# A change to a kernel

A Trainium2 kernel in raw Bass. Each change is traced through the code before it is run; then its result is given, and at the end why.

## The inputs

From the reference program:

~~~python
kernel_name = 'mk_gnn_resnorm_d1_gnn_r32_c59dbb'
_drawn_inputs = setup_inputs
def setup_inputs(seed: int=0):
    np.random.seed(seed)
    _w = jnp.asarray
    def _rec_inputs():
        import jax
        import jax.numpy as jnp
        _gk = jax.random.key(seed)
        x = -0.0003713 + 1 * jax.random.normal(jax.random.fold_in(_gk, 1), (3125, 256), jnp.float32)
        src = jax.random.randint(jax.random.fold_in(_gk, 2), (50000,), 0, 3125, jnp.int32)
        dst = jax.random.randint(jax.random.fold_in(_gk, 3), (50000,), 0, 3125, jnp.int32)
        _o = jnp.argsort(dst, stable=True)
        src = src[_o]
        dst = dst[_o]
        edge_type_8 = jax.random.randint(jax.random.fold_in(_gk, 12), (50000,), 0, 8, jnp.int32)
        return (x, src, dst, edge_type_8)
    x, src, dst, edge_type_8 = _rec_inputs()
    def _L0_gnn_setup():
        import jax, jax.numpy as jnp
        import numpy as np
        N, E = (50000, 25000)
        IN = HID = OUT = 256
        K = 3
        def _gcn_norm(edge_index, num_nodes):
            row, col = (edge_index[0], edge_index[1])
            deg = jax.ops.segment_sum(jnp.ones((edge_index.shape[1],), jnp.float32), col, num_segments=num_nodes)
            dis = jnp.where(deg > 0, jax.lax.rsqrt(jnp.maximum(deg, 1.0)), 0.0)
            return dis[row] * dis[col]
        def _tagconv(x, src, dst, norm, W, b):
            out = x @ W[0]
            h = x
            for k in range(1, K + 1):
                msg = norm[:, None] * h[src]
                h = jax.ops.segment_sum(msg, dst, num_segments=x.shape[0])
                out = out + h @ W[k]
            return out + b
        key = jax.random.key(seed)
        ks = jax.random.split(key, 9)
        s = 0.02
        return {'x': jax.random.normal(ks[0], (N, IN), dtype=jnp.float32), 'edge_index': jax.random.randint(ks[1], (2, E), 0, N, dtype=jnp.int32), 'edge_type': jax.random.randint(ks[2], (E,), 0, 8, dtype=jnp.int32), 'W1': jax.random.normal(ks[3], (K + 1, IN, HID), dtype=jnp.float32) * s, 'b1': jnp.zeros((HID,), dtype=jnp.float32), 'W2': jax.random.normal(ks[4], (K + 1, HID, HID), dtype=jnp.float32) * s, 'b2': jnp.zeros((HID,), dtype=jnp.float32), 'W3': jax.random.normal(ks[5], (K + 1, HID, OUT), dtype=jnp.float32) * s, 'b3': jnp.zeros((OUT,), dtype=jnp.float32)}
    _L0_gnn_all = _L0_gnn_setup()
    _L0_gnn_in = {k: v for k, v in _L0_gnn_all.items() if k in ('W1', 'b1', 'W2', 'b2', 'W3', 'b3')}
    del _L0_gnn_all
    return {'x': x, 'src': src, 'dst': dst, 'edge_type_8': edge_type_8, 'L0_gnn_W1': _L0_gnn_in['W1'], 'L0_gnn_b1': _L0_gnn_in['b1'], 'L0_gnn_W2': _L0_gnn_in['W2'], 'L0_gnn_b2': _L0_gnn_in['b2'], 'L0_gnn_W3': _L0_gnn_in['W3'], 'L0_gnn_b3': _L0_gnn_in['b3']}
def setup_inputs(seed=0):
    import zlib
    import numpy as np
    out = dict(_drawn_inputs(seed))
    spreads = {'L0_gnn_b1': (0.0, 0.544), 'L0_gnn_b2': (0.0, 0.1), 'L0_gnn_b3': (0.0, 0.1)}
    factors = {'L0_gnn_W1': 3.608}
    for name, (base, spread) in spreads.items():
        noise = np.random.default_rng([zlib.crc32(name.encode()), seed]).standard_normal(out[name].shape)
        drawn = base * np.exp(spread * noise) if base else spread * noise
        out[name] = jnp.asarray(drawn.astype(out[name].dtype))
    for name, factor in factors.items():
        out[name] = (out[name] * factor).astype(out[name].dtype)
    return out
~~~

## The kernel

This version passes the check below. Parts that the changes do not touch are left out, as marked.

~~~python
from contextlib import ExitStack
import concourse.bass as bass
from concourse import mybir
P = 128
N = 3125
E = 50000
F = 256
NT = 25
NP = NT * P
TAIL = N - (NT - 1) * P
EVEN = TAIL // 16 * 16
WIN = 128
GRAN = 16
GD = 5
GS = 4
# ... lines 16 to 22 left out
NTB = -(-N // GD) - BT
# ... lines 24 to 26 left out
TC = TAILAT - BT * GD
NQ = 3
QW = 5
QK = -(-BH // P)
HALF = 64
GH = 32
GV = 5
PG = 2
PW = PG * GV
PF = PW - 1
NPAIR = -(-(N - ND) // (PG * GH))
NE = NPAIR * PW
NR = NE + NTB
# ... lines 40 to 46 left out
SGW = 18
# ... lines 48 to 50 left out
HP = 125
# ... lines 52 to 54 left out
QB = 2 * QW + 1
MID = (GD - 1) / 2
VALID = MID * MID + 0.5
KEYS = NT * GD
BV = 8
NB = -(-NW // BV)
NO = 3
CST = 22
SPREAD = 17
RULED = 24
OUTSIDE = 4096.0
LONGER = {2: 5, 5: 10, 8: 15, 12: 20, 15: 25, 18: 30}
# ... lines 67 to 80 stand in the diff
VL = 2
RB = 4
SC = 64.0
SV = 16.0
EPS = 1e-5
XC = (0, 4, 8, 12, 17, 21, 25)
# ... lines 87 to 100 left out
I32 = mybir.dt.int32
# ... lines 102 to 111 left out
def schedule():
    out = [("P", 0, 3, t) for t in range(NT)]
    for L in range(3):
        for k in (2, 1, 0):
            done, at, turned, fresh = [], 0, 0, []
            steps = FIRST if (L, k) == (0, 2) else LONGER if (L, k) in LONG else LAST if (L, k) == (2, 0) else STEPS
            for i, t in enumerate(dense(L, k)):
# ... lines 119 to 123 left out
                    out += [("S", 0, k, tile_of(st)) for st in sequence(L, k)[at:steps.get(i, at)] if st % GV == 0]
                out.append(("P", L, k, t))
                if k == 0 and L < 2:
# ... lines 127 to 129 left out
                    turned = len(done)
# ... lines 131 to 134 left out
                        out.append(("P", L, k, tile_of(s)))
# ... lines 136 to 164 left out
    before = hops[:hops.index((L, k))]
    return NGA * len(before) + PF * sum(hop in LONG for hop in before)
def ring(sched):
    slots, use, before = list(range(NFIRST)), {}, {}
    out = {}
    for L, k, s in (it[1:] for it in sched if it[0] == "G"):
# ... lines 171 to 179 left out
def general_path(nc, x, edges, Ws, bb, vd, out, A8, bank, cst, dg, w, g, lnb, identf, onesf, S, s_msg):
# ... lines 181 to 226 left out
    def deg_pe(e, i, n0):
        e.wait_ge(S["s_lp"], i + n0 + 1)
        e.matmul(DG[:, 0:NT], oh[:, 0:P], oh[:, P:P + NT], start=False, stop=False,
                 skip_group_check=True).then_inc(S["s_ld"], 1)
# ... lines 231 to 244 left out
    def turned(t):
        for c in range(2):
            op("pe", lambda e, c=c: e.transpose(bank[6][:, c * P:(c + 1) * P], gt[:, c * P:(c + 1) * P],
                                                identf[:, :]))
        op("dve", lambda e: e.tensor_copy(gTs[:, :, t * P:(t + 1) * P],
                                          bank[6][:, 0:F].rearrange("p (c m) -> p c m", c=2)))
# ... lines 251 to 262 left out
    for L in range(3):
# ... lines 264 to 270 left out
        for k in (2, 1, 0):
            for q in range(NQ):
# ... lines 273 to 290 left out
                def hop_pe(e, i, n0, ms=s_msg[loops[0] - 1], tiles=tiles, accs=accs):
                    e.wait_ge(S["s_lp"], 2 * i + n0 + n0 - NCH + 2)
                    e.wait_ge(ms, i * 16 + 16)
                    for n, t in enumerate(tiles):
                        mm = e.matmul(accs[t], oh[:, n * P:(n + 1) * P], msg, start=False, stop=False,
                                      skip_group_check=True)
                    mm.then_inc(S["s_ld"], 1)
# ... lines 298 to 358 left out
def groups_of(i):
    last = [-1] + [(P * (j + 1) - 1) // GW for j in range(TD)] + [NG - 1]
    return list(range(last[i] + 1, last[i + 1] + 1)) if i < len(DENSE) else []
def trailing(sched, empty, split):
# ... lines 363 to 366 left out
    def ends():
        return [("V",) + it[1:] for it in waiting]
    for it in sched:
# ... lines 370 to 377 left out
        L, k, t = it[1:]
# ... lines 379 to 405 left out
def bass_tag_gnn_layernorm(nc, x, xt, table, heads, edges, Ws, bs, vd, vh, out):
# ... lines 407 to 411 left out
    for it in SCHED:
# ... lines 413 to 430 left out
    for L, k in HOPS:
# ... lines 432 to 436 left out
    with ExitStack() as ctx:
# ... lines 438 to 444 left out
        AT = sb("AT", [P, NT, TC + HALF], F16)
        V = [sb(f"V{i}", [P, NT, 512], F16) for i in range(2)]
        SG = sb("SG", [P, NE, GH], F8)
        KS = sb("KS", [P, NR], I32)
        KD = sb("KD", [P, NR], F16)
        found = sb("found", [4 * NPAIR, 1], F32)
        less = sb("less", [4 * NPAIR, 1], F32)
        per = sb("per", [NR, 8], F32)
        mid = sb("mid", [NR, 2], F32)
        tk = sb("tk", [P, 5, NTB], F32)
        GB = sb("GB", [P, NSLOT, 512], F16)
# ... lines 456 to 458 left out
        identf = sb("identf", [P, P], F32)
# ... lines 460 to 485 left out
        OB = w1[:, 0:NO * P * BV].rearrange("p (r u j v) -> p r u j v", r=NO, u=BV // VL, v=VL)
        iotaB = w1[:, 3072:3072 + P * VL].rearrange("p (j v) -> p j v", v=VL)
        KKb = w1[:, 3328:3328 + QK * P]
        OK = g2[:, 0:NO * KEYS * BV].rearrange("p (r u j v) -> p r u j v", r=NO, u=BV // VL, v=VL)
        KBb = g2[:, 3008:3008 + QK * P]
        v0 = V[0][:, :, :].rearrange("p a b -> p (a b)")
        g1 = gT[:, :, :, :, :].rearrange("p a b c d -> p (a b c d)")
        gb = GB[:, :, :].rearrange("p a b -> p (a b)")
        U2 = HV // VL
        OH = v0[0:HP, 6400:6400 + HV * HALF].rearrange("p (u j v) -> p u j v", u=U2, v=VL)
        OQ = v0[0:HP, 8192:8192 + HV * QB].rearrange("p (u j v) -> p u j v", u=U2, v=VL)
        OG = v0[0:HP, 8704:8704 + HV * 4 * NPAIR].rearrange("p (u j v) -> p u j v", u=U2, v=VL)
        iotaQ = gb[:, 0:QB * VL].rearrange("p (j v) -> p j v", v=VL)
        iotaG = gb[:, 64:64 + 4 * NPAIR * VL].rearrange("p (j v) -> p j v", v=VL)
        rules = gb[0:1, 2048:2048 + 16 * NR].bitcast(F32).rearrange("p (d r) -> p d r", r=NR)
        ruled = gb[0:8, 5632:5632 + 2 * NR].bitcast(F32)
        place = gb[0:NR, 4096:4096 + 2 * P].bitcast(F32)
# ... lines 503 to 509 stand in the diff
        hpf, hqf, hs = (tf[0:HP, 128 + 16 * i:128 + 16 * i + HV // 2].bitcast(F16) for i in range(3))
        upto = tf[0:HALF, 192:192 + QB]
        keys = (tf, g[:, 0:2, :].rearrange("p a b -> p (a b)"))
        bank = [ps(f"pb{i}", [P, 512], F32) for i in range(8)]
        bank_of, free, user = {}, [0, 1, 2, 5, 6], {}
        for e, (L, k, t) in p_of.items():
            few = (L, k) == (0, 2) or (L, k) == (0, 3) and not 10 <= t < 17
            if (L, k) == (0, 3) and t < len(PAIRED):
                b = PAIRED[t]
            elif (L, k, t) == (0, 2, 0) or k < 3 and t not in dense(L, k):
# ... lines 520 to 536 left out
        TB = bank[3:5]
        CB = bank[3]
        BB = bank[5:7]
# ... lines 540 to 543 left out
        S = {n: sem(n) for n in names}
# ... lines 545 to 547 left out
        s_x = [sem(f"s_x{i}") for i in range(len(XC) - 1)]
        s_ol = [sem(f"s_ol{i}") for i in range(RB)]
        s_msg = [sem(f"s_msg{i}") for i in range(9 * NQ)]
        s_gl = [sem(f"s_gl{i}") for i in range(QW + 1)]
# ... lines 552 to 576 left out
        def _(sp):
# ... lines 578 to 580 left out
            def keep(L, k, n):
# ... lines 582 to 584 left out
                if t < NT - 1:
                    sp.dma_start(vh[b][t * P:t * P + P, :], V[b][:, t, :]).then_inc(s_vd[b], 16)
                    return
                sp.dma_start(vh[b][t * P:t * P + HALF, 0:F], V[b][0:HALF, t, 0:F]).then_inc(s_vd[b], 16)
                sp.dma_start(vh[b][t * P:t * P + HALF, F:512], V[b][HALF:P, t, 0:F]).then_inc(s_vd[b], 16)
# ... lines 590 to 621 left out
            sp.dma_start(ruled, rules).then_inc(S["s_rl"], 16)
# ... lines 623 to 658 left out
        def _(pool):
            iota = dict(channel_multiplier=0, allow_small_or_imprecise_dtypes=True)
            pool.memset(ones16[:, :], 1.0).then_inc(S["s_cst"], 1)
            pool.iota(iotaB, pattern=[[1, P], [0, VL]], base=0, **iota).then_inc(S["s_cst"], 1)
            pool.iota(iotaQ, pattern=[[1, QB], [0, VL]], base=0, **iota).then_inc(S["s_cst"], 1)
            pool.memset(gb[0:HALF, 512:512 + 6 * P].bitcast(F32), 1.0).then_inc(S["s_cst"], 1)
            pool.wait_ge(S["s_cst"], 4)
            pool.affine_select(out=m_low, in_=m_low, compare_op=ALU.is_gt, fill=0.0, base=0,
                               pattern=[[1, P]], channel_multiplier=-1).then_inc(S["s_cst"], 1)
            pool.affine_select(out=m_from, in_=m_from, compare_op=ALU.is_ge, fill=0.0, base=0,
                               pattern=[[-1, P]], channel_multiplier=1).then_inc(S["s_cst"], 1)
            pool.affine_select(out=m_past, in_=m_past, compare_op=ALU.is_gt, fill=0.0, base=-HALF,
                               pattern=[[1, P]], channel_multiplier=-1).then_inc(S["s_cst"], 1)
            pool.wait_ge(S["s_cst"], 5)
            pool.affine_select(out=m_low, in_=m_low, compare_op=ALU.is_ge, fill=0.0, base=HALF,
                               pattern=[[-1, P]], channel_multiplier=1).then_inc(S["s_cst"], 1)
            for j, (step, first) in enumerate(((PG * GH, ND), (PG * GH, ND + PG * GH), (PG * GH, ND + GH),
                                               (GD, BT * GD))):
                pool.iota(iotaG[:, NPAIR * j:NPAIR * (j + 1), :], pattern=[[step, NPAIR], [0, VL]], base=first - JZ,
                          **iota).then_inc(S["s_cst"], 1)
            pool.iota(thr[:, 0, :], pattern=[[GD * P, QW]], base=0, channel_multiplier=GD,
                      allow_small_or_imprecise_dtypes=True).then_inc(S["s_cst"], 1)
            pool.memset(identf[:, :], 0.0).then_inc(S["s_cst"], 1)
            pool.wait_ge(S["s_cst"], 14)
            pool.tensor_scalar(thr[:, 1, :], thr[:, 0, :], MID, 0.0, ALU.add, ALU.add).then_inc(S["s_cst"], 1)
            pool.affine_select(out=identf[:, :], in_=identf[:, :], compare_op=ALU.not_equal, fill=1.0, base=0,
                               pattern=[[-1, P]], channel_multiplier=1).then_inc(S["s_cst"], 1)
            pool.iota(thS[:, :], pattern=[[-2, GD + 1]], base=GD, **iota).then_inc(S["s_cst"], 1)
# ... lines 687 to 693 left out
            pool.memset(onesf[:, :], 1.0).then_inc(S["s_cst"], 1)
# ... lines 695 to 698 left out
            pool.memset(mine, 0.0).then_inc(S["s_pc"], 1)
# ... lines 700 to 714 left out
            pool.iota(rules[:, 3, NE:NR], pattern=[[GD, NTB]], base=BT * GD, **iota).then_inc(S["s_pc"], 1)
# ... lines 716 to 726 left out
            for n, many in enumerate((float(E), 0.0, 17.0, float(E))):
                pool.memset(want[:, n:n + 1], many).then_inc(S["s_cst"], 1)
            steps5 = 0
            def done5(ins):
                nonlocal steps5
                steps5 += 1
                ins.then_inc(S["s_ps5"], 1)
                pool.wait_ge(S["s_ps5"], steps5)
            def factors():
                pool.wait_ge(S["s_dg"], 4)
                pool.wait_ge(S["s_c0"], 1)
                pool.tensor_scalar(cst[:, 1, :], cst[:, 0, :], SC, 0.0, ALU.mult, ALU.add).then_inc(S["s_cs"], 1)
                pool.tensor_scalar(cst[:, 7, :], dg[:, 7, :], 0.5 / SX, 0.0, ALU.mult, ALU.add).then_inc(S["s_sm"], 1)
                pool.tensor_scalar(cst[:, 3, :], dg[:, 5, :], 2.0 / SV, 0.0, ALU.mult, ALU.add).then_inc(S["s_cs"], 1)
                pool.tensor_scalar(cst[:, 4, :], dg[:, 5, :], 2.0 / (SV * SC), 0.0, ALU.mult,
                                   ALU.add).then_inc(S["s_cs"], 1)
                pool.memset(AT[:, :, TC + TAIL:TC + HALF], 0.0).then_inc(S["s_at0"], 1)
            def fetch_edges():
                pool.wait_ge(S["s_cp5"], 2)
# ... lines 746 to 752 stand in the diff
                pool.wait_ge(S["s_pc"], RULED + 1)
                done5(pool.tensor_scalar(mid[:, 1:2], mid[:, 0:1], per[:, 1:2], per[:, 7:8], ALU.mult, ALU.add))
                done5(pool.tensor_scalar(place, place, per[:, 2:3], mid[:, 1:2], ALU.mult, ALU.add))
                done5(pool.tensor_scalar(place, place, -1.0, 0.0, ALU.max, ALU.min))
                done5(pool.tensor_scalar(place, place, OUTSIDE, per[:, 3:4], ALU.mult, ALU.subtract))
# ... lines 758 to 765 stand in the diff
                pool.wait_ge(S["s_a2"], t + 1)
                if t >= RB:
                    pool.wait_ge(S["s_v"], t - RB + 1)
                pool.tensor_scalar(t1[0:r, t % RB, :], V[0][0:r, t, 0:F], SC, 0.0, ALU.mult,
                                   ALU.add).then_inc(S["s_hs64"], 1)
            pool.wait_ge(S["s_dg"], 3)
# ... lines 772 to 791 stand in the diff
                was = None
                for st in (it[3] for it in SCHED if it[:3] == ("G", L, k)):
                    for d, p in fetches(st):
                        slot, _, before = RING[fetched(L, k) + d]
                        if before not in (None, was):
                            name, count = free_of[before]
                            pool.wait_ge(S[name], count)
                        was = before
                        pool.indirect_dma_start(GB[:, slot, :], None, vh[vbuf[(L, k + 1)]][:, :],
# ... lines 801 to 804 left out
        def _(act):
            act.wait_ge(S["s_cst"], 1)
            act.activation(lnb[:, 0, 0:1], ones16[:, 0:1], ACT.Sign)
            act.wait_ge(S["s_w"], 16)
            act.activation(Whl[:, 0, :, 3, 0:F], W3, ACT.Copy, scale=SW).then_inc(S["s_whi"], 1)
            def x_high(c):
# ... lines 811 to 818 stand in the diff
                act.wait_ge(s_xl[u % RB], 16 * (u // RB + 1))
                act.activation(high, xr[:, u % RB, :], ACT.Copy, scale=SV).then_inc(S["s_wi"], 1)
                act.wait_ge(S["s_wi"], 2 * u + 1)
                if u >= 2:
                    act.wait_ge(S["s_wq"], u - 1)
                act.activation(scratch, high, ACT.Copy, scale=SC).then_inc(S["s_wi"], 1)
            def scale_start(k, t):
                act.wait_ge(S["s_pj"], s_no[(0, k, t)] + 1)
                acc = PB[pe_no[(0, k, t)]][:, 0:512 if t < NT - 1 else F]
                act.activation(acc, acc, ACT.Copy, scale=cst[:, 7, t:t + 1]).then_inc(S["s_pm"], 1)
# ... lines 829 to 832 left out
            act.wait_ge(S["s_cst"], 17)
# ... lines 834 to 839 left out
            act.wait_ge(S["s_cst"], 18)
            act.activation(lnb[:, 1, 0:2], onesf[:, :], ACT.Sqrt)
            act.wait_ge(S["s_gc"], 1)
            act.wait_ge(S["s_pc"], 3)
            act.activation(found[:, :], bank[5][0:4 * NPAIR, 0:1], ACT.Relu, bias=less[:, :]).then_inc(S["s_cp5"], 1)
            act.wait_ge(S["s_dg"], 1)
            act.activation(dg[:, 2, :], dg[:, 1, :], ACT.Sqrt).then_inc(S["s_sq"], 1)
            def kept(c):
                act.wait_ge(S["s_kt"], c + 1)
                act.activation(KBb[:, KQ * P * c:KQ * P * (c + 1)], TB[1][:, 0:KQ * P], ACT.Copy).then_inc(S["s_ka"], 1)
            kept(0)
            def columns(gi):
                n = min(GS, NW - gi * GS)
                act.wait_ge(S["s_vis"], gi + 1)
                z, at = (A8, gi * GW) if gi * GW < NC else (AT, gi * GW - NC)
                to = z[:, :, at:at + n * GD]
                act.activation(to.rearrange("p a (g w) -> p a g w", w=GD),
                               BB[gi % 2][:, 0:n * KEYS].rearrange("p (g a w) -> p a g w", a=NT, w=GD),
                               ACT.Copy, saturate=False).then_inc(S["s_ev"], 1)
            def last_rows(i):
                act.wait_ge(S["s_ev"], groups_of(i)[-1] + 1)
                if i == TD:
                    act.wait_ge(S["s_at0"], 1)
                    act.activation(AT[HALF:P, NT - 1, :], AT[0:HALF, NT - 1, :], ACT.Copy,
                                   scale=1.0 / SC).then_inc(S["s_at"], 1)
                    return
                act.activation(A8[HALF:P, NT - 1, i * P:(i + 1) * P], A8[0:HALF, NT - 1, i * P:(i + 1) * P], ACT.Copy,
                               scale=1.0 / SC, saturate=False).then_inc(S["s_at"], 1)
            def scaled(ms):
                act.wait_ge(S["s_nr"], turn(ms[0]) + 1)
                for m in ms:
                    ln = lnb[0:rows(order[(2, 0)][m]), spot(m), :]
                    y = g[0:rows(order[(2, 0)][m]), m % RB, :]
# ... lines 873 to 897 stand in the diff
                    continue
                if it[0] == "B":
                    if it[1] > max(max(gs) for gs in BEHIND_V.values()):
# ... lines 901 to 906 left out
                if it[0] == "T":
# ... lines 908 to 912 left out
                    act.activation(gT[:, t, :, 0, :], TB[j % 2][:, 0:F].rearrange("p (c m) -> p c m", c=2),
                                   ACT.Copy, scale=1.0 / SC).then_inc(S["s_th"], 1)
# ... lines 915 to 917 left out
                if (L, k) == (0, 3):
                    if what == "V":
                        act.wait_ge(S["s_ps"], (t | 1 if t < len(PAIRED) else t) + 1)
# ... lines 921 to 925 left out
                if what == "V":
# ... lines 927 to 935 left out
                    if k == 1 and L < 2 and n < 8:
                        act.wait_ge(S["s_vis"], NG)
                        act.wait_ge(S["s_s5"], 2 + -(-NE // SGW))
# ... lines 939 to 952 left out
                act.activation(t1[0:r, e % RB, :], lo, ACT.Copy, scale=sc).then_inc(S["s_a1"], 1)
                if k == 0 and by_queue(L + 1, t) and L < 2:
                    n = n_of[(L, k, t)]
                    act.wait_ge(S["s_yg"], x_no[(L + 1, t)] + 1)
                    act.activation(split[n % 2][:, :, 0, :], g[:, n % 2, :].rearrange("p (c m) -> p c m", c=2),
                                   ACT.Copy, scale=1.0 / SC).then_inc(S["s_yh"], 1)
# ... lines 959 to 977 left out
        def _(pe):
            def emptied(was):
                if was[1] > 0:
                    pe.wait_ge(S["s_v"], v_no[was] + 1)
# ... lines 982 to 989 stand in the diff
                    pe.wait_ge(S["s_ev"], gi - 1)
                for k in range(min(GS, NW - gi * GS)):
                    vis = GS * gi + k
                    b = vis // BV
                    if k == 0 or vis % BV == 0:
                        pe.wait_ge(S["s_ob"], 2 * b + 2)
                    mm = pe.matmul(BB[gi % 2][:, k * KEYS:(k + 1) * KEYS], OB[:, b % NO, vis % BV // VL, :, vis % VL],
                                   OK[:, b % NO, vis % BV // VL, :, vis % VL], start=(k == 0), stop=True, skip_group_check=True)
                mm.then_inc(S["s_vis"], 1)
            pe.wait_ge(S["s_cst"], 1)
            for i in range(HN):
                pe.wait_ge(S["s_oh"], 2 + (i >= 2 * (U2 // 2)))
                mm = pe.matmul(bank[0][0:HALF, 0:QB], OH[:, i // VL, :, i % VL], OQ[:, i // VL, :, i % VL],
                               start=(i == 0), stop=(i == HN - 1), skip_group_check=True)
            mm.then_inc(S["s_cnt"], 1)
            pe.wait_ge(S["s_cst"], 8)
            pe.wait_ge(S["s_up"], 1)
            for n, (m, a) in enumerate(((m_low, 1), (m_from, 0), (m_past, 2))):
                mm = pe.matmul(bank[7][:, 0:QW], m, upto[:, a:a + 2 * QW - 1:2], start=(n == 0), stop=(n == 2),
                               skip_group_check=True)
            mm.then_inc(S["s_cnt"], 1)
            pe.wait_ge(S["s_og"], 1)
            for i in range(HN):
                mm = pe.matmul(bank[5][0:4 * NPAIR, 0:1], OG[:, i // VL, :, i % VL], ones16[0:HP, 0:1], start=(i == 0),
                               stop=(i == HN - 1), skip_group_check=True)
            mm.then_inc(S["s_gc"], 1)
            def first_projection(t):
                e = pe_no[(0, 3, t)]
                if e in user and t >= len(PAIRED):
                    emptied(p_of[user[e]])
                if bank_of[e] > 4 and t >= len(PAIRED):
                    pe.wait_ge(S["s_ev"], len(groups_of(0)))
                pe.wait_ge(S["s_xd"], next(c for c in range(len(XC)) if t < XC[c]))
                acc = first_acc(t)
                r = P if t < NT - 1 else HALF
                for c in range(2):
                    for half, part in ((0, slice(0, F)), (0, slice(F, 512)), (1, slice(0, F))):
                        mm = pe.matmul(acc, gT[:, t, c, half, 0:r], Whl[:, 0, c, 3, part],
                                       start=(c == 0 and half == 0 and part.start == 0),
                                       stop=(c == 1 and half == 1), skip_group_check=True)
                mm.then_inc(S["s_ps"], 1)
            pe.wait_ge(S["s_wl"], 1)
            for t in range(6):
                first_projection(t)
            pe.wait_ge(S["s_pl5"], 2)
            pe.wait_ge(S["s_dw"], 3)
            for b in range(GD):
                for i in range(GD):
                    at = P * b - i + GD - 1
                    mm = pe.matmul(bank[7][:, b:b + GD * (QW - 1) + 1:GD], places[:, at:at + P], dgh[:, :, i],
                                   start=(b == 0 and i == 0), stop=(i == GD - 1), skip_group_check=True)
# ... lines 1041 to 1069 stand in the diff
                for m in range(2):
                    mm = pe.transpose(TB[1][:, m * P:m * P + NR], wf[0:NR, m * P:(m + 1) * P],
                                      identf[0:NR, 0:NR])
                mm.then_inc(S["s_t5"], 1)
            def tail(L, k, acc):
                t, at = NT - 1, (NT - 1) * P
                hi, lo = acc[0:HALF, 0:F], acc[HALF:P, 0:F]
                for c in range(2):
                    pe.matmul(hi, gT[:, t, c, 0, 0:HALF], Whl[:, L % 2, c, k, 0:F], start=(c == 0),
                              stop=(k == 3 and c == 1), skip_group_check=True)
                    pe.matmul(lo, gT[:, t, c, 0, 0:HALF], Whl[:, L % 2, c, k, F:512], start=(c == 0), stop=False,
                              skip_group_check=True)
                for c in range(2):
                    mm = pe.matmul(lo, gT[:, t, c, 1, 0:HALF], Whl[:, L % 2, c, k, 0:F], start=False,
                                   stop=(k == 3 and c == 1), skip_group_check=True)
                return mm
            def project(L, k, t, acc):
                for c in range(2):
                    pe.matmul(acc[:, :], gT[:, t, c, 0, :], Whl[:, L % 2, c, k, :], start=(c == 0), stop=False,
                              skip_group_check=True)
                    mm = pe.matmul(acc[:, F:512], gT[:, t, c, 1, :], Whl[:, L % 2, c, k, 0:F], start=False,
                                   stop=(k == 3 and c == 1), skip_group_check=True)
                return mm
            def started(k, t):
                e = pe_no[(0, k, t)]
                acc = PB[e]
# ... lines 1096 to 1102 stand in the diff
                r, high, low = (P, acc[:, :], slice(0, 512)) if t < NT - 1 else (HALF, acc[0:HALF, 0:F], slice(0, F))
                for c in range(2):
                    pe.matmul(high, gT[:, t, c, 0, 0:r], Whl[:, 0, c, k, low], start=(c == 0), stop=False,
                              skip_group_check=True)
                    if t == NT - 1:
                        pe.matmul(acc[HALF:P, 0:F], gT[:, t, c, 0, 0:r], Whl[:, 0, c, k, F:512], start=(c == 0),
                                  stop=False, skip_group_check=True)
                for c in range(2):
# ... lines 1111 to 1116 stand in the diff
                acc = bank[7]
                if st % GV == 0 and L == 0:
                    pe.wait_ge(S["s_pm"], s_no[(L, k, t)] + 1)
                elif st % GV == 0:
                    emptied(p_of[user[e]])
# ... lines 1122 to 1125 left out
                for j, (d, p) in enumerate(multiplied(st)):
                    if (L, k) == (0, 2):
                        pe.wait_ge(S["s_s5"], 3 + p // SGW)
                    slot, use, _ = RING[fetched(L, k) + d]
                    pe.wait_ge(s_gb[slot], 16 * use)
                    if t == NT - 1:
                        for m in range(2):
                            at = HALF * m + GH * j
                            mm = pe.matmul(acc[at:at + GH, 0:F], SG[:, p, :], GB[:, slot, F * m:F * (m + 1)],
                                           start=False, stop=last_step(st), skip_group_check=True)
                        continue
                    mm = pe.matmul(acc[GH * j:GH * j + GH, :], SG[:, p, :], GB[:, slot, :], start=False,
                                   stop=last_step(st), skip_group_check=True)
                mm.then_inc(S["s_ps" if last_step(st) else "s_gm"], 1)
            def work(it, within={}):
# ... lines 1141 to 1146 left out
                if it[0] == "T":
# ... lines 1148 to 1154 left out
                    elif j == 1:
                        pe.wait_ge(S["s_s5"], 2)
                    else:
                        pe.wait_ge(S["s_kb"], QK // KQ)
                    for c in range(2):
                        at = 2 + j % 2
                        mm = pe.transpose(TB[j % 2][:, c * P:(c + 1) * P], g[:, at, c * P:(c + 1) * P],
                                          identf[:, :])
                    mm.then_inc(S["s_tp"], 1)
# ... lines 1164 to 1166 left out
                if k < 3 and t not in dense(L, k):
                    reckon(L, k, t)
                    return
                if (L, k) == (0, 3):
# ... lines 1171 to 1178 stand in the diff
                elif e in user:
                    emptied(p_of[user[e]])
                if (L, k, t) == (0, 1, 0):
                    pe.wait_ge(S["s_ev"], NG)
# ... lines 1183 to 1186 left out
                elif k == 3:
                    pe.wait_ge(S["s_tl"], t_no[(L, t)] + 1)
                acc = PB[e]
                if L > 0:
                    mm = tail(L, k, acc) if t == NT - 1 else project(L, k, t, acc)
                if k < 3 and t == NT - 1:
                    src = V[vbuf[(L, k + 1)]]
                    if (L, k) == (0, 1):
                        pe.wait_ge(S["s_at"], len(DENSE))
                    for a in range(NT - 1):
                        for other in within.get(a, ()):
                            work(other)
                        pe.matmul(acc[0:HALF, 0:F], AT[:, a, TC:TC + HALF], src[:, a, 0:F], start=False, stop=False,
                                  skip_group_check=True)
                        pe.matmul(acc[HALF:P, 0:F], AT[:, a, TC:TC + HALF], src[:, a, F:512], start=False,
                                  stop=(a == NT - 2), skip_group_check=True)
                    mm = pe.matmul(acc[0:HALF, 0:F], AT[:, NT - 1, TC:TC + HALF], src[:, NT - 1, 0:F], start=False,
                                   stop=True, skip_group_check=True)
                elif k < 3:
                    src = V[vbuf[(L, k + 1)]]
                    coming = groups_of(t + 1) if (L, k) == (0, 2) else []
                    if (L, k) == (0, 2):
                        pe.wait_ge(S["s_ev"], groups_of(t)[-1] + 1)
# ... lines 1210 to 1215 stand in the diff
                        elif n % 3 == 0 and n // 3 < len(coming):
                            build(coming[n // 3])
                        if t == 0:
                            pe.wait_ge(S["s_v"], v_no[(L, k + 1, a)] + 1)
                        if a < NT - 1:
                            mm = pe.matmul(acc[:, :], A8[:, a, t * P:(t + 1) * P], src[:, a, :], start=False,
                                           stop=(n == NT - 1), skip_group_check=True)
# ... lines 1223 to 1225 left out
                        mm = pe.matmul(acc[:, 0:F], A8[:, a, t * P:(t + 1) * P], src[:, a, 0:F], start=False,
                                       stop=(n == NT - 1), skip_group_check=True)
                mm.then_inc(S["s_ps"], 1)
                reckon(L, k, t)
            def reckon(L, k, t):
                if (L, k, n_of[(L, k, t)]) == (2, 0, 13):
                    pe.wait_ge(S["s_ck"], 1)
                    pe.transpose(CB[0:17, 0:P], chk[:, 0:17], identf[:, :]).then_inc(S["s_pk"], 1)
# ... lines 1234 to 1240 left out
            for it in SCHED:
# ... lines 1242 to 1244 left out
                if k == 3 and it[1] == 0 and t >= AHEAD:
                    within.setdefault(t - AHEAD, []).append(it)
                elif k == 3 and it[1] > 0 and hop_over:
                    within.setdefault(LATER[sum(map(len, within.values()))], []).append(it)
                elif it[0] == "S":
                    place = MID_G if starts else LEAD if it[1:] == (0, 2, DENSE[1]) else MID_D
                    starts.append(it)
                    within.setdefault(place, []).append(it)
# ... lines 1253 to 1265 stand in the diff
            kk = 0
            def link(ins):
                nonlocal kk
                kk += 1
# ... lines 1270 to 1282 left out
            dve.wait_ge(S["s_cst"], 3)
# ... lines 1284 to 1294 left out
            dve.tensor_copy(upto, bank[0][0:HALF, 0:QB]).then_inc(S["s_up"], 1)
            dve.wait_ge(S["s_cnt"], 2)
            dve.tensor_scalar(idx[:, 0:QW], bank[7][:, 0:QW], -1.0, 0.0, ALU.add, ALU.max).then_inc(S["s_idx"], 1)
            dve.wait_ge(S["s_cst"], 12)
# ... lines 1299 to 1340 left out
            def kept(c):
                n = KQ * P
                dve.wait_ge(S["s_kt"], c + 1)
                dve.tensor_scalar(KKb[:, n * c:n * (c + 1)], TB[0][:, 0:n], MID - VALID, None,
                                  ALU.add).then_inc(S["s_kb"], 1)
            dve.wait_ge(S["s_cst"], 15)
# ... lines 1347 to 1371 left out
            dve.tensor_scalar(dg[:, 1, :], bank[7][:, 0:NT], 1.0, None, ALU.max).then_inc(S["s_dg"], 1)
            dve.tensor_copy(dg[:, 0, :], bank[7][:, 0:NT]).then_inc(S["s_dg"], 1)
            dve.wait_ge(S["s_dg"], 1)
            dve.reciprocal(dg[:, 3, :], dg[:, 1, :]).then_inc(S["s_dg"], 1)
# ... lines 1376 to 1385 left out
            dve.reciprocal(dg[:, 5, :], dg[:, 7, :]).then_inc(S["s_dg"], 1)
            kept(0)
            nb = 0
            def onehots(gi):
                nonlocal nb
                while nb < NB and BV * nb <= GS * (gi + 1) - 1:
                    if BV * nb % (KQ * P) == 0:
                        dve.wait_ge(S["s_kb"], BV * nb // (KQ * P) + 1)
                        dve.wait_ge(S["s_ka"], BV * nb // (KQ * P) + 1)
                    if nb >= NO:
                        dve.wait_ge(S["s_vis"], (BV * (nb - NO) + BV - 1) // GS + 1)
                    at = slice(BV * nb, BV * (nb + 1))
                    U = BV // VL
                    kb, kk_ = (z[:, at].rearrange("p (u v) -> p u v", v=VL).unsqueeze(2) for z in (KBb, KKb))
                    dve.tensor_tensor(OB[:, nb % NO], iotaB.unsqueeze(1).broadcast_to([P, U, P, VL]),
                                      kb.broadcast_to([P, U, P, VL]), ALU.is_equal).then_inc(S["s_ob"], 1)
# ... lines 1402 to 1408 stand in the diff
                    dve.wait_ge(S["s_s5"], 2)
                dve.tensor_tensor(SG[:, p0:p1, :], iotaB[:, 0:GH, 0].unsqueeze(1).broadcast_to([P, p1 - p0, GH]),
                                  KD[:, p0:p1].unsqueeze(2).broadcast_to([P, p1 - p0, GH]),
                                  ALU.is_equal, saturate=False).then_inc(S["s_s5"], 1)
# ... lines 1413 to 1419 left out
            def verdict(part):
                if part == 0:
                    verdict_maxima()
                elif part == 1:
# ... lines 1424 to 1454 left out
            def turned():
                dve.wait_ge(S["s_t5"], 1)
                dve.tensor_copy(KS[:, :], TB[1][:, 0:NR]).then_inc(S["s_s5"], 1)
                dve.tensor_copy(KD[:, :], TB[1][:, P:P + NR]).then_inc(S["s_s5"], 1)
            def tail_keys():
                s_, d_ = KS[:, NE:NR], KD[:, NE:NR]
                ai, bi = tk[:, 0, :].bitcast(I32), tk[:, 1, :].bitcast(I32)
                dl, sq, kf = tk[:, 2, :], tk[:, 3, :], tk[:, 4, :]
                dve.wait_ge(S["s_s5"], 2)
                dve.wait_ge(S["s_ka"], QK // KQ)
                dve.wait_ge(S["s_kb"], QK // KQ)
# ... lines 1466 to 1473 left out
            was = None
            for it in trailing([it for it in SCHED if it[0] != "S"], 4, 6):
                if was == ("V", 0, 3, 3):
                    dve.wait_ge(S["s_cs"], 4)
                if was in MARKS:
# ... lines 1479 to 1501 stand in the diff
                    _, L, t = it
                    if by_queue(L, t):
                        continue
                    j = t_no[(L, t)]
                    dve.wait_ge(S["s_th"], j + 1)
                    dve.scalar_tensor_tensor(gT[:, t, :, 1, :], gT[:, t, :, 0, :], -SC,
                                             TB[j % 2][:, 0:F].rearrange("p (c m) -> p c m", c=2),
# ... lines 1509 to 1513 left out
                if (L, k) == (0, 3):
                    if what == "V":
                        r = P if t < NT - 1 else HALF
                        lo = V[0][:, t, F:512] if t < NT - 1 else V[0][HALF:P, t, 0:F]
                        dve.wait_ge(S["s_hs64"], t + 1)
                        if t < len(PAIRED):
# ... lines 1520 to 1657 left out
~~~

## The check

Each version is built for the chip and then run in the instruction-level simulator with its race detector on. The run must end, and the outputs must be finite and agree with the reference within bounds. A version can fail by a data race, a semaphore race, a deadlock, NaN or inf, wrong values, a read of memory that it has not written, or a refusal by the build. The simulator fills memory that was never written with NaN and refuses most reads of bytes that still belong to an earlier tile.

## Change 1, to the kernel above

~~~diff
--- before.py
+++ after.py
@@ -67,14 +67,14 @@
 LAST = {4: 5, 8: 10, 11: 15, 15: 20, 18: 25}
 LAG = 3
 LATER = (0, 2, 5, 9, 10, 15)
-AHEAD = 9
-BEHIND_P = {6: (4, 5), 7: (6,)}
+AHEAD = 10
 KEYED = {("V", 0, 3, 7): 0, ("V", 0, 3, 15): 1}
-BEHIND_V = {3: (0, 1), 5: (2, 3), 6: (4, 5), 7: (6,), 19: (7,), 21: (8,), 23: (9,), 24: (10,)}
+TURNED = 4
+BEHIND_V = {1: (0, 1), 2: (2, 3), 3: (4, 5, 6), 19: (7,), 21: (8,), 23: (9,), 24: (10,)}
 SECOND = 11
-MARKS = {("V", 0, 3, 1): 3, ("V", 0, 3, 3): 5, ("V", 0, 3, 5): 7, ("V", 0, 3, 9): 9, ("V", 0, 3, 18): 11, ("V", 0, 3, 22): 13}
+MARKS = {("V", 0, 3, 0): 7, ("V", 0, 3, 9): 9, ("V", 0, 3, 18): 11, ("V", 0, 3, 22): 13}
 SPLITS = {("V", 0, 3, 8): 3, ("V", 0, 3, 11): 4, ("V", 0, 3, 14): 5}
-PAIRED = (6, 6, 2, 2)
+PAIRED = (0, 0, 1, 1, 2, 2, 3, 3, 4, 4)
 MID_D, MID_G, LEAD = 8, 14, 16
 NW1 = 6
 AQ = (0, 1, 2)
@@ -503,7 +503,8 @@
         mine = gb[0:4 * NPAIR, 4608:4608 + 8 * NR].bitcast(F32).rearrange("p (j r) -> p j r", r=NR)
         places = gb[:, 1344:1344 + GD * P + GD - 1]
         m_low, m_from, m_past = (gb[0:HALF, 512 + 2 * P * i:512 + 2 * P * (i + 1)].bitcast(F32) for i in range(3))
-        G = g1[:, 8960:8960 + 4 * P * (QW + 1)].bitcast(I32).rearrange("p (q s e) -> p q s e", q=QW + 1, s=2)
+        G = g1[:, 8960:8960 + 4 * P * QW].bitcast(I32).rearrange("p (q s e) -> p q s e", q=QW, s=2)
+        GE = gb[0:NR, 6400:6400 + 4 * P].bitcast(I32).rearrange("p (s e) -> p s e", s=2)
         wf, tf = (z[:, :, :].rearrange("p a b -> p (a b)") for z in (w, t1))
         gf = v0[:, 10240:10240 + 2 * P * QW].bitcast(F32)
         hI, hm, hp, hq = (tf[0:HP, 32 * i:32 * i + HV].bitcast(I32) for i in range(4))
@@ -746,7 +747,7 @@
                 done5(pool.tensor_scalar(mid[:, 0:1], per[:, 4:5], float(FULL), per[:, 5:6], ALU.add, ALU.min))
                 done5(pool.tensor_scalar(idx[0:NR, QW:QW + 1], mid[:, 0:1], per[:, 0:1], per[:, 6:7], ALU.mult,
                                          ALU.add))
-                pool.indirect_dma_start(G[0:NR, QW, :, :].rearrange("p s e -> p (s e)"), None, table[:, :],
+                pool.indirect_dma_start(GE.rearrange("p s e -> p (s e)"), None, table[:, :],
                                         bass.IndirectOffsetOnAxis(ap=idx[0:NR, QW:QW + 1], axis=0))\
                     .then_inc(s_gl[QW], 16)
             def place_edges():
@@ -758,8 +759,8 @@
             def pass_edges():
                 pool.wait_ge(S["s_ki"], 1)
                 pool.wait_ge(s_gl[QW], 16)
-                pool.tensor_copy(wf[0:NR, 0:P], G[0:NR, QW, 0, :]).then_inc(S["s_k5"], 1)
-                done5(pool.tensor_copy(wf[0:NR, P:2 * P], G[0:NR, QW, 1, :]))
+                pool.tensor_copy(wf[0:NR, 0:P], GE[:, 0, :]).then_inc(S["s_k5"], 1)
+                done5(pool.tensor_copy(wf[0:NR, P:2 * P], GE[:, 1, :]))
                 pool.tensor_tensor(wf[0:NR, P:2 * P], wf[0:NR, P:2 * P], place, ALU.add).then_inc(S["s_k5"], 1)
             def enlarged(t):
                 r = P if t < NT - 1 else HALF
@@ -772,20 +773,14 @@
             done5(pool.tensor_scalar(dg[:, 4, :], dg[:, 0, :], 1.0, 0.0, ALU.min, ALU.add))
             pool.tensor_tensor(cst[:, 0, :], dg[:, 3, :], dg[:, 4, :], ALU.mult).then_inc(S["s_c0"], 1)
             pool.wait_ge(S["s_kt"], 1)
-            for t in range(RB):
+            for t in range(2):
                 enlarged(t)
             factors()
-            for t in range(RB, 6):
+            for t in range(2, NT):
                 enlarged(t)
             fetch_edges()
-            for t in range(6, 9):
-                enlarged(t)
             place_edges()
-            for t in range(9, 12):
-                enlarged(t)
             pass_edges()
-            for t in range(12, NT):
-                enlarged(t)
             pool.wait_ge(S["s_s5"], 2)
             for h, (L, k) in enumerate(HOPS):
                 pool.wait_ge(s_vd[vbuf[(L, k + 1)]], 16 * (NT + 1) * (h // 2 + 1))
@@ -811,8 +806,6 @@
                 act.wait_ge(s_x[c], 16)
                 if XC[c + 1] > 17:
                     act.wait_ge(S["s_ki"], QK // KQ)
-                if XC[c + 1] > 21:
-                    act.wait_ge(S["s_k5"], 2)
                 high, xs = x_part(c, 0)
                 act.activation(high, xs, ACT.Copy, scale=SX).then_inc(S["s_xh"], 1)
             def w_high(u, high, scratch):
@@ -873,25 +866,24 @@
                     act.activation(y, y, ACT.Identity, scale=ln[:, 9:10], bias=ln[:, 10:11]).then_inc(S["s_o"], 1)
             was = None
             for it in trailing(SCHED, 0, 2):
-                if was == ("V", 0, 3, 3):
-                    act.wait_ge(S["s_gc"], 2)
-                    act.activation(per[:, :], bank[7][0:NR, 0:8], ACT.Copy).then_inc(S["s_cp5"], 1)
                 if KEYED.get(was) == 1:
                     kept(1)
+                    act.wait_ge(S["s_gc"], 2)
+                    act.activation(per[:, :], TB[1][0:NR, 2 * F - 8:2 * F], ACT.Copy).then_inc(S["s_cp5"], 1)
                 if was and was[:3] == ("V", 0, 3):
+                    if was[3] == 3:
+                        act.wait_ge(S["s_sm"], 1)
+                        scale_start(2, 0)
                     for gi in BEHIND_V.get(was[3], ()):
                         columns(gi)
                         if gi == groups_of(0)[-1]:
                             last_rows(0)
-                if was == ("V", 0, 3, 3):
+                if was == ("V", 0, 3, 4):
                     act.wait_ge(S["s_cs"], 4)
                     act.wait_ge(S["s_sm"], 1)
                     act.activation(cst[HALF:P, 7, NT - 1:NT], cst[0:HALF, 7, NT - 1:NT], ACT.Copy).then_inc(S["s_sm"], 1)
                 if was in SPLITS:
                     x_high(SPLITS[was])
-                if was == ("V", 0, 3, 7):
-                    act.wait_ge(S["s_sm"], 2)
-                    scale_start(2, 0)
                 was = it
                 if it[0] == "S":
                     scale_start(*it[2:])
@@ -982,8 +974,8 @@
                 else:
                     pe.wait_ge(S["s_d1"], pe_no[was] - NT + 1)
             def build(gi):
-                if gi == 1:
-                    emptied((0, 3, 1))
+                if gi == 0:
+                    pe.wait_ge(S["s_cp5"], 1)
                 if gi == len(groups_of(0)):
                     emptied(p_of[last_init])
                 if gi >= 2:
@@ -1041,29 +1033,22 @@
             mm.then_inc(S["s_deg"], 1)
             def selected():
                 pe.wait_ge(S["s_rl"], 16)
-                pe.wait_ge(S["s_dg"], 2)
-                pe.matmul(bank[7][0:NR, 0:8], ruled, identf[0:8, 0:8], start=True, stop=False, skip_group_check=True)
+                pe.matmul(TB[1][0:NR, 2 * F - 8:2 * F], ruled, identf[0:8, 0:8], start=True, stop=False, skip_group_check=True)
                 pe.wait_ge(S["s_pc"], RULED)
                 pe.wait_ge(S["s_cp5"], 1)
                 for j in range(4):
-                    mm = pe.matmul(bank[7][0:NR, 4 + j:5 + j], mine[:, j, :], found[:, :], start=False, stop=(j == 3),
+                    mm = pe.matmul(TB[1][0:NR, 2 * F - 4 + j:2 * F - 3 + j], mine[:, j, :], found[:, :], start=False, stop=(j == 3),
                                    skip_group_check=True)
                 mm.then_inc(S["s_gc"], 1)
             def swapped(c):
                 pe.wait_ge(S["s_ki"], c + 1)
                 if c > 0:
-                    pe.wait_ge(S["s_kb"], c)
-                    pe.wait_ge(S["s_ka"], c)
+                    emptied((0, 3, len(PAIRED) - 1))
                 for m in range(2):
                     for q in range(KQ):
                         at = KQ * P * m + P * q
                         mm = pe.transpose(TB[m][:, q * P:(q + 1) * P], keys[c][:, at:at + P], identf[:, :])
                 mm.then_inc(S["s_kt"], 1)
-            pe.wait_ge(S["s_cst"], 16)
-            swapped(0)
-            selected()
-            for gi in range(4):
-                build(gi)
             def turned():
                 pe.wait_ge(S["s_k5"], 2)
                 pe.wait_ge(S["s_ka"], QK // KQ)
@@ -1096,7 +1081,7 @@
                 if e in user:
                     emptied(p_of[user[e]])
                 if t == 0:
-                    pe.wait_ge(S["s_cp5"], 2)
+                    pe.wait_ge(S["s_dg"], 2)
                     pe.wait_ge(S["s_wq"], 6 - 2 * k)
                     if k < 2:
                         pe.wait_ge(S["s_ev"], NG)
@@ -1111,6 +1096,20 @@
                     mm = pe.matmul(acc[0:r, 0:F], gT[:, t, c, 1, 0:r], Whl[:, 0, c, k, 0:F], start=False, stop=False,
                                    skip_group_check=True)
                 mm.then_inc(S["s_pj"], 1)
+            pe.wait_ge(S["s_cst"], 16)
+            swapped(0)
+            for gi in range(len(groups_of(0))):
+                build(gi)
+                if gi == 0:
+                    pe.wait_ge(S["s_kb"], 1)
+                    first_projection(6)
+                if gi == 1:
+                    started(2, 0)
+                if gi == 3:
+                    first_projection(7)
+            pe.wait_ge(S["s_ka"], 1)
+            for t in (8, 9):
+                first_projection(t)
             def gather(L, k, st):
                 t = tile_of(st)
                 e = pe_no[(L, k, t)]
@@ -1171,8 +1170,7 @@
                     first_projection(t)
                     if t == 15:
                         swapped(1)
-                    if t == NT - 2:
-                        turned()
+                        selected()
                     return
                 if L == 0:
                     pe.wait_ge(S["s_pm"], s_no[(L, k, t)] + 1)
@@ -1210,6 +1208,8 @@
                     for n, a in enumerate(order[(L, k + 1)] if t == 0 else range(NT)):
                         for other in within.get(n, ()):
                             work(other)
+                        if (L, k, t, n) == (0, 2, 1, TURNED):
+                            turned()
                         if (L, k, t) == (0, 2, 0):
                             for gi in coming[(n - SECOND) // 2:(n - SECOND) // 2 + 1] if n >= SECOND and (n - SECOND) % 2 == 0 else ():
                                 build(gi)
@@ -1253,13 +1253,8 @@
                 elif it[0] == "P" and (starts or (k, t) == (2, 0)):
                     work(it, within)
                     within, starts = {}, []
-                elif it[:3] != ("P", 0, 3) or t >= 6:
+                elif it[:3] != ("P", 0, 3) or t >= len(PAIRED):
                     work(it)
-                if it[:3] == ("P", 0, 3):
-                    for gi in BEHIND_P.get(t, ()):
-                        build(gi)
-                    if t == 7:
-                        started(2, 0)
             ending(pe, "pe", told(pe))
         @block.vector
         def _(dve):
@@ -1402,7 +1397,7 @@
                     dve.tensor_tensor(OK[:, nb % NO], iotaB[:, 0:KEYS, :].unsqueeze(1).broadcast_to([P, U, KEYS, VL]),
                                       kk_.broadcast_to([P, U, KEYS, VL]), ALU.is_equal).then_inc(S["s_ob"], 1)
                     nb += 1
-            onehots((BV - 1) // GS)
+            onehots(5)
             def chosen(c):
                 p0, p1 = SGW * c, min(SGW * c + SGW, NE)
                 if c == 0:
@@ -1479,23 +1474,23 @@
                     onehots(MARKS[was])
                 if was in SPLITS:
                     x_low(SPLITS[was])
-                if was == ("V", 0, 3, 5):
+                if was == ("V", 0, 3, 2):
                     x_low(2)
                 if was in KEYED:
                     if KEYED[was] == 0:
                         keyed(1, 1)
                     else:
                         kept(1)
-                if was == ("V", 0, 3, NT - 3):
-                    turned()
                 was = it
                 if it[0] == "B":
                     onehots(it[1])
                     continue
                 if it[0] == "A":
-                    if SGW * it[1] < NE:
-                        chosen(it[1])
-                    if it[1] == 2:
+                    if it[1] == 1:
+                        turned()
+                    if it[1] > 0 and SGW * (it[1] - 1) < NE:
+                        chosen(it[1] - 1)
+                    if it[1] == 3:
                         tail_keys()
                     continue
                 if it[0] == "T":
~~~

### Trace

1. The hunks, in order:
 - Constants: `AHEAD` 9→10. `BEHIND_P` goes and `TURNED = 4` arrives. `BEHIND_V`, `MARKS` and `PAIRED` change. Ten first projections now sit in pairs on banks 0 to 4.
 - Buffers: `G` shrinks to `QW` entries in gT. `GE` is new, at GB columns 6400:6912.
 - Pool: the edge gather and its two copies use `GE`. `enlarged` becomes 2, then `factors()`, then 23 more, then the edge steps.
 - ACT: `x_high` loses its `s_k5` wait. The `per` copy moves behind V15 and reads `TB[1][0:NR, 504:512]`. `scale_start(2, 0)` moves behind V3.
 - PE: `build(0)` waits `s_cp5`. `selected` writes bank 4 and is called behind `swapped(1)`. `swapped(1)` waits for tile 9. `started` waits `s_dg` 2. The preamble interleaves builds and projections. `turned` moves into hop (0,2), tile 1, n = 4.
 - DVE: `onehots(5)` comes first. `x_low(2)` moves behind V2. `turned` moves to A1 and `chosen` shifts by one.

2. Does `GE` fit its use? 4·128 = 512 fp16 columns are 256 int32, split as s = 2, e = 128. The DMA fills them, and Pool waits `s_gl[QW]` 16 before both copies. `ruled` starts at 5632 and takes 2·NR columns, so with NR ≤ 128 it ends by 5888. `mine` starts at 4608 and takes 8·NR ≤ 1024. Neither reaches 6400. Pool issues ring gathers only after `pool.wait_ge(S["s_s5"], 2)`, which follows the copies through PE and DVE. `NSLOT` is left out, so the upper bound is not proven.

3. May `x_high` drop `s_k5`? `G` now ends at 8960 + 2560 = 11520. The removed entry held 11520:12032, which is gT tiles 22.5 to 23.5. The rest of `G` stays behind the kept `s_ki` wait for `XC[c + 1] > 17`. This closes.

4. Preamble banks. Bank 5 held the `found` sums. ACT reads them and increments `s_cp5`, and `if gi == 0: pe.wait_ge(S["s_cp5"], 1)` now orders `build(0)` after it. Bank 6 no longer holds a pair, so dropping `emptied((0, 3, 1))` is sound. Tiles 6 and 7 go to bank 3 after `s_kb` 1, DVE's read of `TB[0]`. Tiles 8 and 9 go to bank 4 after `s_ka` 1, ACT's read of `TB[1]`. Pairs are protected by ACT's wait `(t | 1 ...) + 1`: V8 waits `s_ps` 10.

5. Can the builds deadlock? `onehots(5)` makes blocks 0, 1 and 2 (visits 0 to 23), or `s_ob` 6. Builds 0 and 1 need `s_ob` 2, 2 and 3 need 4, 4 and 5 need 6.
 - `build(2)` needs `s_ev` 1, from `columns(0)` behind V1, which needs `s_ps` 2. Six projections are already done.
 - `build(3)` needs `s_ev` 2, also from V1. `build(4)` and `build(5)` need 3 and 4, from `columns(2)`, `columns(3)` behind V2.
 - `build(6)` needs `s_ev` 5, `columns(4)` behind V3, and block 3. `MARKS` at V0 calls `onehots(7)`, which waits `s_vis` (0+7)//4+1 = 2, already passed.
 V6 needs `s_ps` 8, met by `first_projection(7)` after `build(3)`. No cycle.

6. `started(2, 0)` after `build(1)`: bank 7's degrees are read by two DVE operations ahead of `s_dg` 2, and the selector sums no longer use bank 7. Its wait `s_wq` 2 depends on low-weight operations in left-out lines. ACT's `scale_start(2, 0)` behind V3 waits `s_pj` 1 and `s_sm` 1. Pool reaches `factors()` after two tiles, and column 0 does not need the second `s_sm` increment.

7. Pool order: t1 holds `keys[0]`, and Pool waits `s_kt` 1 before the first `enlarged`. `fetch_edges` waits `s_cp5` 2, given behind ACT's V15. Pool has all 25 tiles before it, and these need only V items, so there is no loop back.

8. `swapped(1)` at t = 15. It waits `s_ki` 2 and `emptied((0, 3, 9))`, so banks 3 and 4 are drained. It transposes into `TB[1][:, q * P:(q + 1) * P]`. `keys[1]` is `g[:, 0:2, :]`, 512 columns, which fits two halves of KQ·P = 256. So the keys fill columns 0:256 of bank 4 and `s_kt` becomes 2.

9. PE then runs `selected()` at once. Its first write is `pe.matmul(TB[1][0:NR, 2 * F - 8:2 * F], ruled, ..., start=True ...)` into bank 4, columns 504:512. Who may still be using bank 4? ACT's `kept(1)`: `act.wait_ge(S["s_kt"], c + 1)`, then an activation reading `TB[1][:, 0:KQ*P]`, then `s_ka` 2. Does anything in `selected` wait for that read?
 - `s_rl` 16 is a DMA of the rules.
 - `s_pc` RULED comes from Pool's constant work.
 - `s_cp5` 1 was already needed by `build(0)`.
 - No wait on `s_ka` 2 exists there. The next `s_ka` wait is in `turned`, later.
 Both sides are released by the same point, the end of `swapped(1)`. PE writes bank 4 while ACT reads it, on partitions 0 to NR-1, so the quadrants coincide. The columns are disjoint, but the Trainium skill's PSUM page says that two engines in one bank and quadrant collide whatever the columns, and that PSUM must be guarded by bank and quadrant. The `start=True` also acts on the whole bank's written bits, beyond its eight columns.

10. Was the old placement free of this? `selected` wrote bank 7 after `s_dg` 2, DVE's last read there, while `kept(0)` read banks 3 and 4. The conflict is new. The reverse side is sound: ACT copies `per` after its own `kept(1)` and after `s_gc` 2. The four one-column matmuls accumulate on the first's columns 508:512 with `start=False`, as arithmetic intends.

11. `turned` at n = 4 of (0,2,1): it waits `s_k5` 2 and `s_ka` 2. The first implies that Pool has used `per`, so bank 4 is free. DVE copies at A1. `build(14)` at n = 3 precedes the transpose and needs one-hot block 7, made by a B item. Whether that item precedes A1 on DVE is in left-out schedule lines. The number of A items after the shift is also left out.

12. Ranking: the first printed fault is the unordered use of bank 4 at t = 15 by PE's `selected()` and ACT's `kept(1)`. No printed semaphore separates them on any schedule. The deadlock chances in steps 6 and 11 rest on unseen lines. The doubt is whether the detector works by bank or by byte. The pair guard `t | 1` suggests that sharing a bank during a write counts. The forecast is a race by PSUM bank conflict.

Verdict before the run: it fails with a data race (chance of passing: 36 in 100).

### Result

The version failed with a data race.

~~~text
PsumBankConflict: PSUM bank conflict (core 0): Activation READ(pb4) and the earlier PE WRITE(pb4) both use PSUM bank 4, partitions 0-31, and nothing orders them: the earlier instruction is PE instruction #220 and engine Activation is only synchronized with PE instructions through #219.
Prior Instruction I-7338 :  PE Matmult wait:S[s_rl]>=16 out=[dt.float32@pb4_set+504:[[512, 121], [1, 8]]] in=[dt.float32@identf_set:[[128, 8], [1, 8]], dt.float32@GB_set+2816:[[6144, 8], [1, 121]]] start_tensor_calc=True stop_tensor_calc=False tile_size=(32, 128) tile_position=(0, 0) 
Current Instruction I-4954 : ACT Activation wait:S[s_kt]>=2 out=[dt.float16@GB_set+11456:[[12288, 128], [1, 256]]] in=[dt.float32@pb4_set:[[512, 128], [1, 256]], 0, 1, 0] func=ActivationFunctionType.Copy  update:S[s_ka]++1
~~~

## Trying a fix

Step 9 found this fault. PE instruction #220 is the `ruled` matmul that waits `s_rl` 16 and writes `pb4` from column 504; the Activation waiting `s_kt` 2 is `kept(1)`, reading columns 0 to 255, ordered only through #219. A repair must hold the matmul until `s_ka` reaches `QK // KQ`.

~~~diff
--- before.py
+++ after.py
@@ -1034,4 +1034,5 @@
             def selected():
                 pe.wait_ge(S["s_rl"], 16)
+                pe.wait_ge(S["s_ka"], QK // KQ)
                 pe.matmul(TB[1][0:NR, 2 * F - 8:2 * F], ruled, identf[0:8, 0:8], start=True, stop=False, skip_group_check=True)
                 pe.wait_ge(S["s_pc"], RULED)
~~~

`kept(1)` raises `s_ka` to 2 when its read of bank 4 ends, so `selected` then writes an idle bank. ACT waits `s_gc` 2 only after `kept(1)`, and tile 15's own `s_ps` increment precedes the new wait, so no printed cycle arises. PE now stops until ACT has passed V15, so a left-out ACT wait on later PE work could deadlock. The placement of `turned` and the one-hot blocks remain unproven as well. Chance of passing: 66 in 100.

The patched version passed the check.

The run confirms that the wait on `s_ka` removes the conflict and that no deadlock follows in the simulator; the patched version was not run on a chip. The patch cures the fault. It gives up the overlap of the selector matmuls with `kept(1)`. "A repair must hold the matmul" is too strong: ACT's existing wait for `s_gc` 2 could instead stand before `kept(1)`.

## Why change 1 failed

The rule that decides the case is in the message and in the Trainium skill's page on PSUM: two engines in one bank and quadrant must be ordered, even at disjoint columns. Before the change, the selector sums were in bank 7, apart from the key banks.

A chip would be exposed too: the page reports that overlapping accesses of this kind raise `PSUM_COLLISION` and mostly give the reader wrong data. Here that would corrupt `KBb`. Whether the two overlap on a chip in this kernel is not run.

The trace in hindsight. The forecast was right, and step 9 decided it. Step 12's doubt whether the detector works by bank or by byte is settled: the message pairs disjoint columns of one bank. Step 2's open bound also closes, since the message's GB row of 12288 fp16 elements lies well beyond column 6912. Steps 6 and 11 rested on left-out lines (`s_wq`, the B and A items). The patched version keeps those placements and ends, so they do not deadlock in the simulator.

To carry over. When a small accumulation is moved into spare columns of a PSUM bank that another engine may be reading or writing in the same 32-partition quadrant, look for a semaphore that orders that access against the new write. Disjoint columns do not replace it, and a shared release such as `s_kt` orders neither side after the other.
